# A change to a kernel

A Trainium2 kernel in raw Bass. Each change is traced through the code before it is run; then its result is given, and at the end why.

## The inputs

From the reference program:

~~~python
kernel_name = 'mk_decoder_preln_d1_seqx_r8_06d996'
~~~

The reference program's inputs, by name, type and shape:

~~~text
x: float32 [4, 256, 256]
ctx_1024: float32 [4, 256, 128]
L0_attn_Wq: float32 [256, 256]
L0_attn_Wk: float32 [256, 256]
L0_attn_Wv: float32 [256, 256]
L0_attn_Wo: float32 [256, 256]
L0_xattn_Wq: float32 [128, 128]
L0_xattn_bq: float32 [128]
L0_xattn_Wk: float32 [128, 128]
L0_xattn_bk: float32 [128]
L0_ffn_router_w: float32 [256, 64]
L0_ffn_router_bias: float32 [64]
L0_ffn_wg: float32 [64, 256, 64]
L0_ffn_wu: float32 [64, 256, 64]
L0_ffn_wd: float32 [64, 64, 256]
L0_ffn_swg: float32 [2, 256, 256]
L0_ffn_swu: float32 [2, 256, 256]
L0_ffn_swd: float32 [2, 256, 256]
~~~

## The kernel

This version passes the check below. Parts that the changes do not touch are left out, as marked.

~~~python
from contextlib import ExitStack
import concourse.bass as bass
from concourse import mybir
P = 128
ALU = mybir.AluOpType
ACT = mybir.ActivationFunctionType
F32 = mybir.dt.float32
BF16 = mybir.dt.bfloat16
I32 = mybir.dt.int32
U32 = mybir.dt.uint32
AX = mybir.AxisListType
HEADS = 16
EPS = 1e-5
TOP = 4
MASKED = -1e30
PARTS = 6
MISC_BANKS = 4
GROUP = 8
Y_SLOTS = 4
PT_SLOTS = 8
ROW_SLOTS = TOP
SKIPPED = 8192
def stage_order(batches):
    last = batches - 1
    order = [("ln1_stats", 0), ("ln1_apply", 0), ("x_turn", 0), ("qk", 0, 0), ("stack_parts", 0, 0), ("qk", 0, 1), ("stack_parts", 0, 1),
             ("x_weights",)]
    for k in range(batches + 1):
        if k >= 1:
            order.append(("m_turn", k - 1))
        if k <= last:
            order += [("stack", k, t, x, half) for t in range(2) for x in range(2) for half in range(2)]
            order.append(("v", k))
        fill = {h: [] for h in range(HEADS)}
        if k < last:
            fill[0] += [("ln1_stats", k + 1)]
            fill[1] += [("ln1_apply", k + 1)]
            fill[3] += [("x_turn", k + 1)]
            fill[5] += [("qk", k + 1, 0)]
            fill[7] += [("stack_parts", k + 1, 0)]
            fill[9] += [("qk", k + 1, 1)]
            fill[11] += [("stack_parts", k + 1, 1)]
        if 1 <= k <= last + 1:
            fill[2] += [("ctx_turn", k - 1)]
            fill[4] += [("ctx_qk", k - 1)]
            fill[6] += [("energy", k - 1)]
            fill[8] += [("energy_exp", k - 1)]
            fill[12] += [("att_turn", k - 1)]
        if k >= 3:
            fill[0] += [("choose", k - 3)]
        if k >= 2:
            fill[0] += [("o_back", k - 2, 0)]
            fill[1] += [("o_back", k - 2, 1)]
            fill[3] += [("o_turn", k - 2)]
            fill[5] += [("wo", k - 2), ("ln2_stats", k - 2)]
            fill[7] += [("ln2_apply", k - 2), ("ln2_turn", k - 2)]
            fill[9] += [("xattn", k - 2), ("ln3_stats", k - 2)]
            fill[11] += [("ln3_apply", k - 2), ("ln3_turn", k - 2)]
            fill[14] += [("router", k - 2)]
        for h in range(HEADS):
            if k <= last:
                order.append(("scores", k, h))
            if k >= 1:
                order.append(("probs", k - 1, h))
                if h % 2 == 1:
                    order.append(("causal", k - 1, h // 2))
                if h % 4 == 1 and h > 4:
                    order.append(("pv", k - 1, h // 4 - 1))
            order += fill[h]
        if k <= last:
            order.append(("m_parts", k))
        if k >= 1:
            order.append(("pv", k - 1, HEADS // 4 - 1))
    b = last
    order += [("choose", b - 1), ("o_back", b, 0), ("o_back", b, 1), ("o_turn", b), ("wo", b), ("ln2_stats", b), ("ln2_apply", b), ("sh_up", 0), ("ln2_turn", b),
              ("xattn", b), ("ln3_stats", b), ("ln3_apply", b), ("sh_up", 1), ("ln3_turn", b), ("router", b), ("sh_up", 2), ("choose", b),
              ("rank",), ("starts",), ("tiles",), ("positions",)]
    order += [("rows", 0), ("sh_up", 3), ("rows", 1)] + [("sh_down", T) for T in range(4)] + [("rows", 2)]
    for j in range(4):
        order += [("sh_up", 4 + j), ("rows", 3 + j)]
    order += [("rows", 7)] + [("sh_down", T) for T in range(4, 8)]
    return order
IN_MISC = ("x_weights", "x_turn", "qk", "v", "m_turn", "ctx_turn", "ctx_qk", "stack", "energy", "att_turn",
           "o_back", "o_turn", "wo", "ln2_turn", "xattn", "ln3_turn", "router", "pv", "sh_down", "rank", "starts", "tiles")
def decoder_layer(nc, x, ctx, wq, wk, wv, wo, xwq, xbq, xwk, xbk, rw, rb, wg, wu, wd, swg, swu, swd, out):
    B, S, D = x.shape
    C = ctx.shape[2]
    E, _, F = wg.shape
    SH, _, HS = swg.shape
    DK = D // HEADS
    N = B * S
    NT = N // P
    TB = S // P
    DC = D // P
    HC = SH * HS // P
    PAIRS = N * TOP
    MAX_TILES = -(-(PAIRS // P + E) // GROUP) * GROUP
    MIN_LAST = (PAIRS // P - 1) // GROUP
    MAX_LAST = MAX_TILES // GROUP - 1
    ROW = D + 2
    SCALE = float(DK) ** -0.5
    assert TB == 2 and DC == 2 and C == P and HEADS * DK == D and F * 2 == P and D == 2 * P and HC == 4
    ORDER = stage_order(B)
    MISC = {s: i for i, s in enumerate([s for s in ORDER if s[0] in IN_MISC])}
    with ExitStack() as stack:
        def sb(name, shape, dt=F32):
            return stack.enter_context(nc.sbuf_tensor("sb_" + name, shape, dt))
        def sem(name):
            return stack.enter_context(nc.semaphore(name))
        def bank(name):
            return stack.enter_context(nc.psum_tensor("ps_" + name, [P, 512], F32))
# ... lines 111 to 113 left out
        rows_dram = nc.dram_tensor("rows_scratch", (PAIRS + P, ROW), F32, kind="Internal").ap()
        y_dram = nc.dram_tensor("y_scratch", (PAIRS, D), F32, kind="Internal").ap()
        shared_region = sb("attention_or_down", [P, E * D])
        at = [0]
        def part(words):
            at[0] += words
            return shared_region[:, at[0] - words:at[0]]
# ... lines 121 to 133 left out
        xres = sb("xres", [P, NT, D])
        flat = sb("flat", [P, NT, D])
# ... lines 136 to 139 left out
        chosen = sb("chosen", [P, NT, TOP, E], BF16)
        o_t = sb("o_t", [P, 4, S])
        tok = sb("tok", [P, TB, D])
        feat = sb("feat", [P, DC, S])
# ... lines 144 to 149 left out
        ctx_qk = early[:, 1536:2048].rearrange("p (x t) -> p x t", x=2)
        att = early[:, 2048:2560].rearrange("p (t n) -> p t n", t=TB)
# ... lines 152 to 166 left out
        before = sb("before", [E, E])
# ... lines 168 to 170 left out
        iota_p = sb("iota_p", [P, 1])
        neg_half = sb("neg_half", [P, 2])
        pair_info = sb("pair_info", [P, NT * TOP, 2])
        bn = sb("bn", [P, TB, 6])
        mv = sb("mv", [P, TB, 2])
        rstd = sb("rstd", [P, 2])
        m_raw = sb("m_raw", [P, HEADS, 3])
        m_neg = sb("m_neg", [P, TB, HEADS])
        m_rest = sb("m_rest", [P, TB, HEADS])
        m_part = sb("m_part", [P, TB, 3, HEADS], BF16)
        m_t = sb("m_t", [3 * HEADS, S], BF16)
        o_rec = sb("o_rec", [P, HEADS])
        e_max = sb("e_max", [P, 4])
        e_sum = sb("e_sum", [P, 4])
        logits = sb("logits", [P, TB, E])
        biased = sb("biased", [P, TB, E])
        expd = sb("expd", [P, TB, E])
# ... lines 188 to 192 left out
        top_s = sb("top_s", [P, TB, TOP])
# ... lines 194 to 202 left out
        penalty = sb("penalty", [P, MAX_TILES])
        tile_i = sb("tile_i", [P, 2 * MAX_TILES + 1], I32)
        pos_i = sb("pos_i", [P, NT * TOP], I32)
        prod = tok[:, :, :].rearrange("p t (k e) -> p t k e", k=TOP)
        pos_f = sb("pos_f", [P, NT * TOP])
        row_in = early[:, 0:GROUP * ROW].rearrange("p (s r) -> p s r", s=GROUP)
        y_out = o_flat[:, 0:Y_SLOTS * D].rearrange("p (s n) -> p s n", s=Y_SLOTS)
# ... lines 210 to 231 left out
             "emax_ok", "esum_ok", "att_ok", "attt_ok", "res_ok", "flatt_ok", "logits_ok", "expd_ok", "chose_ok", "info_ok"))
        (up_full, sil_ok, hid_ok, down_done, count_ok, span_ok, tiles_ok, pos_ok, iota_ok, xwt_ok) = map(sem, (
            "up_full", "sil_ok", "hid_ok", "down_done", "count_ok", "span_ok", "tiles_ok", "pos_ok", "iota_ok", "xwt_ok"))
        rows_filled = sem("rows_filled")
        row_sent = [sem(f"row_sent{i}") for i in range(ROW_SLOTS)]
        row_here = [sem(f"row_here{i}") for i in range(GROUP)]
        y_sent = [sem(f"y_sent{i}") for i in range(Y_SLOTS)]
# ... lines 239 to 242 left out
        def misc_take(eng, s):
            i = MISC[s]
            if i >= MISC_BANKS:
                eng.wait_ge(misc_free[i % MISC_BANKS], i // MISC_BANKS)
            return misc[i % MISC_BANKS]
        def misc_wait(eng, s):
            i = MISC[s]
            eng.wait_ge(misc_full[i % MISC_BANKS], i // MISC_BANKS + 1)
            return misc[i % MISC_BANKS]
        def full(s):
            return misc_full[MISC[s] % MISC_BANKS]
        def free(s):
            return misc_free[MISC[s] % MISC_BANKS]
        def as_bf16(b):
            return b[:, :].bitcast(BF16)
        def key_blocks(blocks, h):
            v = blocks.rearrange("p (a c) -> p a c", a=3)
            return (v[:, 1::-1, :], v[:, 2, :]) if h % 2 == 0 else (v[:, 1:3, :], v[:, 0, :])
        block = stack.enter_context(nc.Block())
        NG = HEADS // 4
        @block.sync
        def _(sp):
            for b in range(B):
                sp.dma_start(xres[:, b * TB:(b + 1) * TB, :], x[b].rearrange("(t p) d -> p t d", p=P)).then_inc(x_in[b], 16)
                if b == 0:
                    for i, w in enumerate((wq, wk, wv)):
# ... lines 269 to 281 left out
            def load_experts(n):
                nonlocal loads
                for e0, i, w in late[loads:loads + n]:
                    sp.dma_start(gate_up[:, e0:e0 + 8, i, :], w[e0:e0 + 8].rearrange("e (p c) f -> p e (c f)", p=P)).then_inc(gu_in, 16)
                loads += n
# ... lines 287 to 308 left out
            def load_rows(j, i):
                first = nc.sync.value_load(tile_i[0:1, bass.ds(i + MAX_TILES, 1)], min_val=0, max_val=PAIRS)
                if not isinstance(i, int):
                    sp.wait_ge(turned, i - GROUP + 1)
                    sp.wait_ge(pair_here, i - GROUP + 1)
                sp.dma_start(row_in[:, j, :], rows_dram[bass.ds(first, P), :]).then_inc(row_here[j], 16)
# ... lines 315 to 330 left out
        def _(pe):
            def turn(dst, src, idm, s, last):
                ins = pe.transpose(dst, src, idm)
                if last:
                    ins.then_inc(full(s), 1)
            def turn_feat(s, src):
                b = misc_take(pe, s)
                for c in range(DC):
                    for t in range(TB):
                        turn(b[:, (c * TB + t) * P:(c * TB + t + 1) * P], src[:, t, c * P:(c + 1) * P], ident[:, :], s,
                             c == DC - 1 and t == TB - 1)
            pe.wait_ge(ident_ok, 1)
            for s in ORDER:
# ... lines 344 to 379 left out
                elif stage == "scores":
# ... lines 381 to 388 left out
                    R = PARTS * DK
# ... lines 390 to 399 left out
                elif stage == "probs":
# ... lines 401 to 407 left out
                    R = PARTS * DK + 3
# ... lines 409 to 488 left out
                elif stage == "router":
# ... lines 490 to 494 left out
                    for t in range(TB):
                        T = k * TB + t
# ... lines 497 to 516 left out
                elif stage == "sh_down":
                    T, = a
# ... lines 519 to 543 left out
                elif stage == "tiles":
                    pe.wait_ge(span_ok, 2)
                    b = misc_take(pe, s)
                    M = MAX_TILES
# ... lines 548 to 561 left out
            def read_expert(j, i):
                nc.tensor.reg_load(expert[j], tile_i[0:1, bass.ds(i, 1)])
            def expert_of(j):
                return nc.tensor.snap(expert[j], min_val=0, max_val=E - 1)
            def turn_rows(q, j, i):
                pe.wait_ge(row_here[j], q * 16 + 16)
                rows = row_in[:, j, 0:D].rearrange("p (m c) -> p c m", c=DC)
                pe.transpose(xt_b[j % 2][:, 0:P], rows[:, 0, :], ident[:, :])
                pe.transpose(xt_b[j % 2][:, P:2 * P], rows[:, 1, :], ident[:, :]).then_inc(turned, 1)
            def gate_and_up(j, i):
                e = expert_of(j)
                pe.wait_ge(xt_here, i + 1)
                b = gu_b[j % 2]
                for c in range(DC):
                    ins = pe.matmul(b[:, 0:2 * F], xt_in[:, j % 2, c, :], gate_up[:, bass.ds(e, 1), :, c * F:(c + 1) * F],
                                    start=c == 0, stop=c == DC - 1)
                ins.then_inc(gu_done, 1)
            def turn_h(j, i):
                here = i + 1 if isinstance(i, int) else nc.tensor.to_reg(i + 1)
                pe.wait_ge(tiles_ok, 1)
                pe.wait_ge(h_here, here)
                pe.transpose(ht_b[j % 2][0:F, 0:P], h_in[:, j % 2, :], ident[:, :]).then_inc(h_turned, 1)
            def down(j, i):
                e = expert_of(j)
                pe.wait_ge(ht_here, i + 1)
                if not isinstance(i, int) or i >= 2:
                    pe.wait_ge(y_here, i - 1)
                pe.matmul(y_b[j % 2][:, 0:D], ht_in[:, j % 2, :], down_w[:, bass.ds(e, 1), :], start=True, stop=True).then_inc(y_done, 1)
# ... lines 590 to 614 left out
        def _(eng):
            A = nc.scalar
            def load_context(b_):
                eng.dma_start(ctx_sb, ctx[b_].rearrange("(t p) c -> p t c", p=P)).then_inc(ctx_in, 16)
            load_context(0)
            for s in ORDER:
                stage, a = s[0], s[1:]
                if stage == "x_weights":
                    b = misc_wait(eng, s)
                    A.copy(x_wt[:, :, :], b[:, 0:2 * C].rearrange("p (x c) -> p x c", x=2)).then_inc(xwt_ok, 1)
                    eng.wait_ge(xwt_ok, 1)
# ... lines 626 to 671 left out
                elif stage == "probs":
# ... lines 673 to 675 left out
                    if n >= PT_SLOTS:
                        eng.wait_ge(pv_done, (n - PT_SLOTS) // 4 + 1)
                    A.activation(pt[:, h % PT_SLOTS, :], prob_banks[n % 2][:, 0:3 * P], ACT.Exp, scale=SCALE).then_inc(probs_used, 1)
                elif stage == "pv":
                    k, g = a
                    b = misc_wait(eng, s)
                    eng.sem_inc(pv_done, 1)
                    if g == 0 and k >= 1:
                        misc_wait(eng, ("o_back", k - 1, 1))
                    A.copy(o_t[:, g, :], b[:, 0:S]).then_inc(ot_ok, 1)
                    eng.wait_ge(ot_ok, NG * k + g + 1)
                    eng.sem_inc(free(s), 1)
                elif stage in ("o_turn", "ln2_turn"):
                    k, = a
                    b = misc_wait(eng, s)
                    n = 2 * k + (stage == "ln2_turn") + 1
                    if n >= 2:
                        misc_wait(eng, ("wo", k) if stage == "ln2_turn" else ("xattn", k - 1))
                    A.copy(feat[:, :, :], b[:, :].rearrange("p (c t) -> p c t", c=DC)).then_inc(feat_ok, 1)
                    eng.wait_ge(feat_ok, n)
                    eng.sem_inc(free(s), 1)
                elif stage == "ctx_turn":
                    k, = a
                    b = misc_wait(eng, s)
                    if k >= 1:
                        misc_wait(eng, ("ctx_qk", k - 1))
                    A.copy(ctx_t, b[:, 0:S]).then_inc(ctxt_ok, 1)
                    eng.wait_ge(ctxt_ok, k + 1)
# ... lines 704 to 706 left out
                elif stage == "ctx_qk":
# ... lines 708 to 711 left out
                    if k >= 1:
                        misc_wait(eng, ("energy", k - 1))
                    A.activation(ctx_qk[:, 0, :], b[:, 0:S], ACT.Identity, bias=x_bias[:, 0:1])
                    A.activation(ctx_qk[:, 1, :], b[:, S:2 * S], ACT.Identity, bias=x_bias[:, 1:2]).then_inc(ctxqk_ok, 1)
                    eng.wait_ge(ctxqk_ok, k + 1)
                    eng.sem_inc(free(s), 1)
                elif stage == "energy_exp":
                    k, = a
                    eng.wait_ge(emax_ok, k + 1)
                    b = misc_wait(eng, ("energy", k))
                    if k >= 1:
                        misc_wait(eng, ("att_turn", k - 1))
                    for t in range(TB):
                        ins = A.activation(att[:, t, :], b[:, t * S:(t + 1) * S], ACT.Exp, bias=e_max[:, 2 + t:3 + t],
                                           accum_out=e_sum[:, t:t + 1])
                    ins.then_inc(esum_ok, 1)
                    eng.wait_ge(esum_ok, k + 1)
                    eng.sem_inc(free(("energy", k)), 1)
                elif stage == "att_turn":
                    k, = a
                    b = misc_wait(eng, s)
                    if k >= 2:
                        misc_wait(eng, ("xattn", k - 2))
                    A.copy(att_t[:, k % 2, :, :], b[:, :].rearrange("p (c m) -> p c m", c=DC)).then_inc(attt_ok, 1)
                    eng.wait_ge(attt_ok, k + 1)
# ... lines 737 to 743 left out
                elif stage == "router":
                    k, = a
                    eng.wait_ge(logits_ok, k + 1)
                    if k >= 1:
                        eng.wait_ge(chose_ok, k)
                    for t in range(TB):
                        ins = A.activation(expd[:, t, :], logits[:, t, :], ACT.Exp, bias=r_max[:, t:t + 1], accum_out=r_sum[:, t:t + 1])
                    ins.then_inc(expd_ok, 1)
                elif stage == "sh_up":
                    i, = a
# ... lines 754 to 758 left out
                elif stage == "rows":
                    T, = a
                    if T == 0:
                        eng.wait_ge(info_ok, B)
                        misc_wait(eng, ("xattn", B - 1))
                    for slot in range(TOP):
                        if T >= 1:
                            eng.wait_ge(row_sent[slot], 16 * T)
                        A.copy(row_out[:, slot, 0:D], flat[:, T, :])
                        A.copy(row_out[:, slot, D:ROW], pair_info[:, T * TOP + slot, :]).then_inc(rows_filled, 1)
            eng.wait_ge(tiles_ok, 1)
            last = nc.scalar.value_load(tile_i[0:1, 2 * MAX_TILES:2 * MAX_TILES + 1], min_val=MIN_LAST, max_val=MAX_LAST)
            groups = last + 1
            gu_b, y_b = prob_banks, misc[2:4]
            SENT = 16 * GROUP // Y_SLOTS
            def silu(j, i):
                eng.wait_ge(gu_done, i + 1)
                if not isinstance(i, int) or i >= 2:
                    eng.wait_ge(h_here, i - 1)
                A.activation(sil_in[:, j % 2, :], gu_b[j % 2][:, 0:F], ACT.Silu).then_inc(sil_here, 1)
            def weigh(q, j, i):
                eng.wait_ge(y_done, i + 1)
                if not isinstance(i, int) or i >= Y_SLOTS:
                    eng.wait_ge(y_sent[j % Y_SLOTS], q * SENT + j // Y_SLOTS * 16)
                A.activation(y_out[:, j % Y_SLOTS, :], y_b[j % 2][:, 0:D], ACT.Copy, scale=pair_w[:, j:j + 1]).then_inc(y_here, 1)
            for j in range(1, GROUP):
                silu(j - 1, j - 1)
# ... lines 786 to 800 left out
        def _(eng):
            V = nc.vector
            steps = [0]
            def then(ins):
                steps[0] += 1
                ins.then_inc(dve, 1)
                eng.wait_ge(dve, steps[0])
            def stats(k, b_):
                for t in range(TB):
                    ins = V.bn_stats(bn[:, t, :], xres[:, b_ * TB + t, :])
                then(ins)
                for t in range(TB):
                    ins = V.bn_aggr(mv[:, t, :], bn[:, t, :])
                then(ins)
                V.tensor_scalar(mv[:, :, 1], mv[:, :, 1], EPS, None, ALU.add).then_inc(var_ok, 1)
            norm = [0]
            def apply(b_, dst, done):
                norm[0] += 1
                eng.wait_ge(rstd_ok, norm[0])
                for t in range(TB):
                    ins = V.tensor_scalar(dst[:, t, :], xres[:, b_ * TB + t, :], mv[:, t, 0:1], rstd[:, t:t + 1],
                                          ALU.subtract, ALU.mult)
                ins.then_inc(done, 1)
            res = [0]
            for s in ORDER:
                stage, a = s[0], s[1:]
                if stage in ("ln1_stats", "ln2_stats", "ln3_stats"):
                    k, = a
                    if stage == "ln1_stats":
                        eng.wait_ge(x_in[k], 16)
                    stats(stage, k)
                elif stage == "ln1_apply":
                    k, = a
                    apply(k, flat[:, k * TB:(k + 1) * TB, :], ln1_ok)
                elif stage == "ln2_apply":
                    apply(a[0], tok, tok_ok)
                elif stage == "ln3_apply":
                    k, = a
                    apply(k, flat[:, k * TB:(k + 1) * TB, :], ln1_ok)
                elif stage == "qk":
                    k, t = a
                    n = 2 * k + t
                    eng.wait_ge(part1_ok, n + 1)
                    b = misc_wait(eng, s)
                    if n >= 1:
                        eng.wait_ge(stk3_ok, n)
                    V.tensor_tensor(rest, b[:, :], part1, ALU.subtract).then_inc(rest_ok, 1)
                    eng.wait_ge(rest_ok, n + 1)
                    eng.sem_inc(free(s), 1)
# ... lines 850 to 857 left out
                    def three(v):
                        return v.unsqueeze(2).to_broadcast([P, HEADS, 3, DK])
                    def two(v):
                        return v.unsqueeze(2).to_broadcast([P, HEADS, 2, DK])
# ... lines 862 to 884 left out
                elif stage == "m_parts":
                    k, = a
                    eng.wait_ge(scores_used, HEADS * (k + 1))
                    if k >= 1:
                        misc_wait(eng, ("m_turn", k - 1))
                    V.tensor_scalar(m_neg[:, 0, :], m_raw[:, :, 2], -1.0, None, ALU.mult)
                    then(V.tensor_tensor(m_neg[:, 1, :], m_raw[:, :, 0], m_raw[:, :, 1], ALU.max))
                    then(V.tensor_scalar(m_neg[:, 1, :], m_neg[:, 1, :], -1.0, None, ALU.mult))
                    then(V.tensor_copy(m_part[:, :, 0, :], m_neg[:, :, :]))
                    then(V.tensor_tensor(m_rest[:, :, :], m_neg[:, :, :], m_part[:, :, 0, :], ALU.subtract))
                    then(V.tensor_copy(m_part[:, :, 1, :], m_rest[:, :, :]))
                    V.tensor_tensor(m_part[:, :, 2, :], m_rest[:, :, :], m_part[:, :, 1, :], ALU.subtract).then_inc(m_part_ok, 1)
                elif stage == "o_back":
                    k, t = a
                    b = misc_wait(eng, s)
                    heads = b[:, :].rearrange("p (h j) -> p h j", j=32)
                    if t == 0 and k >= 1:
                        misc_wait(eng, ("ln2_turn", k - 1))
                    then(V.reciprocal(o_rec[:, :], heads[:, :, DK]))
                    ins = V.tensor_tensor(tok[:, t, :].rearrange("p (h d) -> p h d", h=HEADS), heads[:, :, 0:DK],
# ... lines 905 to 915 left out
                elif stage == "energy":
                    k, = a
                    b = misc_wait(eng, s)
                    then(V.reduce_max(e_max[:, 0:2], b[:, :].rearrange("p (t n) -> p t n", t=TB), AX.X))
                    V.tensor_scalar(e_max[:, 2:4], e_max[:, 0:2], -1.0, None, ALU.mult).then_inc(emax_ok, 1)
                elif stage == "att_turn":
                    k, = a
                    eng.wait_ge(esum_ok, k + 1)
                    then(V.reciprocal(e_sum[:, 2:4], e_sum[:, 0:2]))
                    for t in range(TB):
                        ins = V.tensor_scalar(att[:, t, :], att[:, t, :], e_sum[:, 2 + t:3 + t], None, ALU.mult)
                    ins.then_inc(att_ok, 1)
                elif stage == "router":
                    k, = a
                    b = misc_wait(eng, s)
# ... lines 931 to 934 left out
                    then(V.reduce_max(r_max[:, :], logits[:, :, :], AX.X))
                    V.tensor_scalar(r_max[:, :], r_max[:, :], -1.0, None, ALU.mult).then_inc(logits_ok, 1)
                    then(V.tensor_tensor(biased[:, :, :], logits[:, :, :], r_bias[:, :].unsqueeze(1).to_broadcast([P, TB, E]), ALU.add))
                    for t in range(TB):
# ... lines 939 to 941 left out
                        ins = V.max_index(top_i[:, t, :], top8[:, t, :], biased[:, t, :])
                    then(ins)
                    then(V.tensor_copy(top_f[:, :, :], top_i[:, :, :]))
                elif stage == "choose":
                    k, = a
                    T0 = k * TB
                    eng.wait_ge(iota_ok, 1)
                    for t in range(TB):
                        ins = V.tensor_tensor(chosen[:, T0 + t, :, :], iota_e[:, :].unsqueeze(1).to_broadcast([P, TOP, E]),
                                              top_f[:, t, 0:TOP].unsqueeze(2).to_broadcast([P, TOP, E]), ALU.is_equal)
                    then(ins)
                    for t in range(TB):
                        with nc.allow_low_precision(reason="sums of at most four ones"):
                            V.reduce_sum(chose[:, T0 + t, :], chosen[:, T0 + t, :, :].rearrange("p k e -> p e k"), AX.X)
                    eng.wait_ge(expd_ok, k + 1)
                    misc_wait(eng, ("ln2_turn", k))
                    for t in range(TB):
                        ins = V.tensor_tensor(prod[:, t], chosen[:, T0 + t, :, :], expd[:, t, :].unsqueeze(1).to_broadcast([P, TOP, E]), ALU.mult)
                    then(ins)
                    V.reduce_sum(top_s[:, :, :], prod, AX.X)
                    then(V.reciprocal(r_sum[:, :], r_sum[:, :]))
                    then(V.tensor_tensor(top_s[:, :, :], top_s[:, :, :], r_sum[:, :].unsqueeze(2).to_broadcast([P, TB, TOP]), ALU.mult))
                    then(V.reduce_sum(top_sum[:, :], top_s[:, :, :], AX.X))
# ... lines 965 to 969 left out
                elif stage == "sh_up":
# ... lines 971 to 975 left out
                    b = (score_banks, prob_banks)[i % 2][1]
                    V.tensor_tensor(hid[:, j, :], b[:, :], sil[:, i % 2, :], ALU.mult).then_inc(hid_ok, 1)
                elif stage == "sh_down":
                    T, = a
# ... lines 980 to 1012 left out
                elif stage == "tiles":
                    M = MAX_TILES
# ... lines 1015 to 1037 left out
            def take_rows(q, j, i):
                eng.wait_ge(row_here[j], q * 16 + 16)
                if not isinstance(i, int):
                    eng.wait_ge(y_sent[j % Y_SLOTS], q * (16 * GROUP // Y_SLOTS) + 16 * (j // Y_SLOTS - 1))
                V.tensor_copy(pair_w[:, j:j + 1], row_in[:, j, D + 1:D + 2])
                V.tensor_tensor(pair_i[:, j:j + 1], row_in[:, j, D:D + 1], penalty[:, bass.ds(i, 1)], ALU.add).then_inc(pair_here, 1)
            def keep_turned(j, i):
                eng.wait_ge(turned, i + 1)
                V.tensor_copy(xt_in[:, j % 2, :, :], xt_b[j % 2][:, 0:2 * P].rearrange("p (c t) -> p c t", c=DC)).then_inc(xt_here, 1)
            def hidden(j, i):
                eng.wait_ge(sil_here, i + 1)
                V.tensor_tensor(h_in[:, j % 2, :], gu_b[j % 2][:, F:2 * F], sil_in[:, j % 2, :], ALU.mult).then_inc(h_here, 1)
            def keep_h(j, i):
                eng.wait_ge(h_turned, i + 1)
                if not isinstance(i, int) or i >= 2:
                    eng.wait_ge(y_done, i - 1)
                V.tensor_copy(ht_in[:, j % 2, :], ht_b[j % 2][0:F, 0:P]).then_inc(ht_here, 1)
# ... lines 1055 to 1072 left out
            for T in range(NT):
                eng.wait_ge(y_loaded[T], 16)
                then(V.tensor_tensor(y_back[:, T, 0:2, :], y_back[:, T, 0:2, :], y_back[:, T, 2:4, :], ALU.add))
                then(V.tensor_tensor(y_back[:, T, 0, :], y_back[:, T, 0, :], y_back[:, T, 1, :], ALU.add))
                V.tensor_tensor(xres[:, T, :], xres[:, T, :], y_back[:, T, 0, :], ALU.add).then_inc(sum_ok, 1)
        @block.gpsimd
        def _(eng):
            G = nc.gpsimd
            steps = [0]
            def then(ins):
                steps[0] += 1
                ins.then_inc(pool, 1)
                eng.wait_ge(pool, steps[0])
# ... lines 1086 to 1090 left out
            def constants():
                G.memset(mask_b[:, :, :], 0.0)
                G.memset(ones[:, :], 1.0)
                G.memset(ones_b[:, :], 1.0)
                then(G.tensor_copy(ident_b[:, :], ident[:, :]))
                for v in v_ones:
                    then(G.memset(v[:, :, :, DK:32], 1.0))
                for st in stacks:
                    then(G.memset(st[96:99, 1, :, :], 1.0))
                then(G.memset(iota_p[:, :], 0.0))
                G.affine_select(out=mask_b[:, :, :], in_=mask_b[:, :, :], pattern=[[0, 2], [-1, P]], compare_op=ALU.is_ge, fill=MASKED, base=0,
                                channel_multiplier=1)
                then(G.affine_select(out=before_b[:, :], in_=ones_b[:, :], pattern=[[1, P]], compare_op=ALU.is_gt, fill=0.0, base=0,
                                     channel_multiplier=-1))
                G.affine_select(out=before[:, :], in_=ones[0:E, 0:E], pattern=[[1, E]], compare_op=ALU.is_gt, fill=0.0, base=0, channel_multiplier=-1)
                then(G.affine_select(out=upto[:, :], in_=ones[0:E, 0:E], pattern=[[1, E]], compare_op=ALU.is_ge, fill=0.0, base=0,
                                     channel_multiplier=-1))
                eng.sem_inc(consts, 1)
            def iotas():
                G.iota(iota_e[:, :], pattern=[[1, E]], base=0, channel_multiplier=0, allow_small_or_imprecise_dtypes=True)
                G.iota(iota_t[:, :], pattern=[[1, MAX_TILES]], base=0, channel_multiplier=0, allow_small_or_imprecise_dtypes=True)
                G.iota(iota_p[:, :], pattern=[[0, 1]], base=0, channel_multiplier=1, allow_small_or_imprecise_dtypes=True)
                then(G.iota(pair_info[:, :, 0].rearrange("p (t k) -> p t k", t=NT), pattern=[[P * TOP, NT], [1, TOP]], base=0,
                            channel_multiplier=TOP, allow_small_or_imprecise_dtypes=True))
                eng.sem_inc(iota_ok, 1)
            norm = 0
            for s in ORDER:
                stage, a = s[0], s[1:]
                if stage in ("ln1_stats", "ln2_stats", "ln3_stats"):
                    norm += 1
                    eng.wait_ge(var_ok, norm)
                    G.tensor_tensor(rstd[:, :], mv[:, :, 1], neg_half[:, :], ALU.pow).then_inc(rstd_ok, 1)
                    if norm == 1:
                        constants()
                        iotas()
                elif stage == "qk":
# ... lines 1127 to 1132 left out
                    p2 = part2.rearrange("p (x h d) -> p x h d", x=2, h=HEADS)
                    G.tensor_tensor(stk[t][:, 0, :, 4, :], r_[:, 0], p2[:, 0], ALU.subtract)
                    G.tensor_tensor(stk[t][:, 1, :, 0, :], r_[:, 1], p2[:, 1], ALU.subtract).then_inc(stk3_ok, 1)
                elif stage == "causal":
                    k, i = a
                    eng.wait_ge(probs_used, k * HEADS + 2 * i + 2)
                    lo = (2 * i) % PT_SLOTS
# ... lines 1140 to 1151 left out
            def send(j, i):
                here = i + 1 if isinstance(i, int) else nc.gpsimd.to_reg(i + 1)
                eng.wait_ge(pos_ok, 1)
                eng.wait_ge(y_here, here)
                G.indirect_dma_start(y_dram, bass.IndirectOffsetOnAxis(pair_i[:, j:j + 1], 0), y_out[:, j % Y_SLOTS, :], None,
                                     bounds_check=bound, oob_is_err=False).then_inc(y_sent[j % Y_SLOTS], 16)
# ... lines 1158 to 1162 left out
_INS = ['x', 'ctx_1024', 'L0_attn_Wq', 'L0_attn_Wk', 'L0_attn_Wv', 'L0_attn_Wo', 'L0_xattn_Wq', 'L0_xattn_bq', 'L0_xattn_Wk',
        'L0_xattn_bk', 'L0_ffn_router_w', 'L0_ffn_router_bias', 'L0_ffn_wg', 'L0_ffn_wu', 'L0_ffn_wd', 'L0_ffn_swg', 'L0_ffn_swu',
        'L0_ffn_swd']
def kernel(**inputs):
# ... lines 1167 to 1171 left out
    for name in _INS:
        a = np.ascontiguousarray(inputs[name])
        arrays[f"in_{name}"] = a
        args.append(nc.dram_tensor(f"in_{name}", a.shape, mybir.dt.from_np(a.dtype), kind="ExternalInput").ap())
    args.append(nc.dram_tensor("out_0", arrays["in_x"].shape, F32, kind="ExternalOutput").ap())
# ... lines 1177 to 1180 left out
~~~

## The check

Each version is built for the chip and then run in the instruction-level simulator with its race detector on. The run must end, and the outputs must be finite and agree with the reference within bounds. A version can fail by a data race, a semaphore race, a deadlock, NaN or inf, wrong values, a read of memory that it has not written, or a refusal by the build. The simulator fills memory that was never written with NaN and refuses most reads of bytes that still belong to an earlier tile.

## Change 1, to the kernel above

~~~diff
--- before.py
+++ after.py
@@ -27,35 +27,55 @@
     for k in range(batches + 1):
         if k >= 1:
             order.append(("m_turn", k - 1))
+        if k >= 2:
+            order += [("o_back", k - 2, 0), ("o_back", k - 2, 1)]
         if k <= last:
             order += [("stack", k, t, x, half) for t in range(2) for x in range(2) for half in range(2)]
             order.append(("v", k))
         fill = {h: [] for h in range(HEADS)}
+        def at(h, *stages):
+            fill[h] += stages
+        if k >= 2:
+            at(0, ("o_turn", k - 2))
         if k < last:
-            fill[0] += [("ln1_stats", k + 1)]
-            fill[1] += [("ln1_apply", k + 1)]
-            fill[3] += [("x_turn", k + 1)]
-            fill[5] += [("qk", k + 1, 0)]
-            fill[7] += [("stack_parts", k + 1, 0)]
-            fill[9] += [("qk", k + 1, 1)]
-            fill[11] += [("stack_parts", k + 1, 1)]
+            at(0, ("ln1_stats", k + 1))
         if 1 <= k <= last + 1:
-            fill[2] += [("ctx_turn", k - 1)]
-            fill[4] += [("ctx_qk", k - 1)]
-            fill[6] += [("energy", k - 1)]
-            fill[8] += [("energy_exp", k - 1)]
-            fill[12] += [("att_turn", k - 1)]
-        if k >= 3:
-            fill[0] += [("choose", k - 3)]
+            at(1, ("ctx_turn", k - 1))
         if k >= 2:
-            fill[0] += [("o_back", k - 2, 0)]
-            fill[1] += [("o_back", k - 2, 1)]
-            fill[3] += [("o_turn", k - 2)]
-            fill[5] += [("wo", k - 2), ("ln2_stats", k - 2)]
-            fill[7] += [("ln2_apply", k - 2), ("ln2_turn", k - 2)]
-            fill[9] += [("xattn", k - 2), ("ln3_stats", k - 2)]
-            fill[11] += [("ln3_apply", k - 2), ("ln3_turn", k - 2)]
-            fill[14] += [("router", k - 2)]
+            at(2, ("wo", k - 2), ("ln2_stats", k - 2))
+        if k < last:
+            at(2, ("ln1_apply", k + 1))
+        if 1 <= k <= last + 1:
+            at(3, ("ctx_qk", k - 1))
+        if k < last:
+            at(4, ("x_turn", k + 1))
+        if k >= 2:
+            at(5, ("ln2_apply", k - 2))
+            at(6, ("ln2_turn", k - 2))
+        if k < last:
+            at(6, ("qk", k + 1, 0))
+        if 1 <= k <= last + 1:
+            at(7, ("energy", k - 1))
+        if k < last:
+            at(8, ("stack_parts", k + 1, 0))
+        if k >= 2:
+            at(8, ("xattn", k - 2), ("ln3_stats", k - 2))
+        if 1 <= k <= last + 1:
+            at(9, ("energy_exp", k - 1))
+        if k < last:
+            at(10, ("qk", k + 1, 1))
+        if k >= 2:
+            at(11, ("ln3_apply", k - 2))
+            at(12, ("ln3_turn", k - 2))
+        if 1 <= k <= last + 1:
+            at(11, ("att_scale", k - 1))
+        if k < last:
+            at(12, ("stack_parts", k + 1, 1))
+        if 1 <= k <= last + 1:
+            at(13, ("att_turn", k - 1))
+        if k >= 2:
+            at(14, ("router", k - 2))
+            at(15, ("hot", k - 2))
         for h in range(HEADS):
             if k <= last:
                 order.append(("scores", k, h))
@@ -68,12 +88,14 @@
             order += fill[h]
         if k <= last:
             order.append(("m_parts", k))
+        if k >= 2:
+            order.append(("choose", k - 2))
         if k >= 1:
             order.append(("pv", k - 1, HEADS // 4 - 1))
     b = last
-    order += [("choose", b - 1), ("o_back", b, 0), ("o_back", b, 1), ("o_turn", b), ("wo", b), ("ln2_stats", b), ("ln2_apply", b), ("sh_up", 0), ("ln2_turn", b),
-              ("xattn", b), ("ln3_stats", b), ("ln3_apply", b), ("sh_up", 1), ("ln3_turn", b), ("router", b), ("sh_up", 2), ("choose", b),
-              ("rank",), ("starts",), ("tiles",), ("positions",)]
+    order += [("o_back", b, 0), ("o_back", b, 1), ("o_turn", b), ("wo", b), ("ln2_stats", b), ("ln2_apply", b), ("sh_up", 0), ("ln2_turn", b),
+              ("xattn", b), ("ln3_stats", b), ("ln3_apply", b), ("sh_up", 1), ("ln3_turn", b), ("router", b), ("hot", b), ("sh_up", 2),
+              ("choose", b), ("rank",), ("starts",), ("tiles",), ("positions",)]
     order += [("rows", 0), ("sh_up", 3), ("rows", 1)] + [("sh_down", T) for T in range(4)] + [("rows", 2)]
     for j in range(4):
         order += [("sh_up", 4 + j), ("rows", 3 + j)]
@@ -100,6 +122,7 @@
     SCALE = float(DK) ** -0.5
     assert TB == 2 and DC == 2 and C == P and HEADS * DK == D and F * 2 == P and D == 2 * P and HC == 4
     ORDER = stage_order(B)
+    NORM = {s[0][:3] + str(s[1]): i for i, s in enumerate([s for s in ORDER if s[0].endswith("_stats")])}
     MISC = {s: i for i, s in enumerate([s for s in ORDER if s[0] in IN_MISC])}
     with ExitStack() as stack:
         def sb(name, shape, dt=F32):
@@ -171,11 +194,12 @@
         iota_p = sb("iota_p", [P, 1])
         neg_half = sb("neg_half", [P, 2])
         pair_info = sb("pair_info", [P, NT * TOP, 2])
-        bn = sb("bn", [P, TB, 6])
-        mv = sb("mv", [P, TB, 2])
-        rstd = sb("rstd", [P, 2])
+        bn = sb("bn", [P, 3, TB, 6])
+        mv = sb("mv", [P, 3, TB, 2])
+        rstd = sb("rstd", [P, 3, TB])
+        shift = sb("shift", [P, 3, TB])
         m_raw = sb("m_raw", [P, HEADS, 3])
-        m_neg = sb("m_neg", [P, TB, HEADS])
+        m_max = sb("m_max", [P, TB, HEADS])
         m_rest = sb("m_rest", [P, TB, HEADS])
         m_part = sb("m_part", [P, TB, 3, HEADS], BF16)
         m_t = sb("m_t", [3 * HEADS, S], BF16)
@@ -203,6 +227,7 @@
         penalty = sb("penalty", [P, MAX_TILES])
         tile_i = sb("tile_i", [P, 2 * MAX_TILES + 1], I32)
         pos_i = sb("pos_i", [P, NT * TOP], I32)
+        exp_hot = feat[:, :, :].rearrange("p c t -> p (c t)").rearrange("p (t k e) -> p t k e", t=TB, k=TOP)
         prod = tok[:, :, :].rearrange("p t (k e) -> p t k e", k=TOP)
         pos_f = sb("pos_f", [P, NT * TOP])
         row_in = early[:, 0:GROUP * ROW].rearrange("p (s r) -> p s r", s=GROUP)
@@ -232,6 +257,7 @@
              "emax_ok", "esum_ok", "att_ok", "attt_ok", "res_ok", "flatt_ok", "logits_ok", "expd_ok", "chose_ok", "info_ok"))
         (up_full, sil_ok, hid_ok, down_done, count_ok, span_ok, tiles_ok, pos_ok, iota_ok, xwt_ok) = map(sem, (
             "up_full", "sil_ok", "hid_ok", "down_done", "count_ok", "span_ok", "tiles_ok", "pos_ok", "iota_ok", "xwt_ok"))
+        erec_ok, hot_ok, exp_hot_ok = map(sem, ("erec_ok", "hot_ok", "exp_hot_ok"))
         rows_filled = sem("rows_filled")
         row_sent = [sem(f"row_sent{i}") for i in range(ROW_SLOTS)]
         row_here = [sem(f"row_here{i}") for i in range(GROUP)]
@@ -619,6 +645,15 @@
             load_context(0)
             for s in ORDER:
                 stage, a = s[0], s[1:]
+                if stage in ("ln1_apply", "ln2_apply", "ln3_apply"):
+                    k, = a
+                    kind = int(stage[2]) - 1
+                    eng.wait_ge(rstd_ok, NORM[stage[:3] + str(k)] + 1)
+                    dst, done = (tok, tok_ok) if kind == 1 else (flat[:, k * TB:(k + 1) * TB, :], ln1_ok)
+                    for t in range(TB):
+                        ins = A.activation(dst[:, t, :], xres[:, k * TB + t, :], ACT.Identity, bias=shift[:, kind, t:t + 1],
+                                           scale=rstd[:, kind, t:t + 1])
+                    ins.then_inc(done, 1)
                 if stage == "x_weights":
                     b = misc_wait(eng, s)
                     A.copy(x_wt[:, :, :], b[:, 0:2 * C].rearrange("p (x c) -> p x c", x=2)).then_inc(xwt_ok, 1)
@@ -691,6 +726,8 @@
                     n = 2 * k + (stage == "ln2_turn") + 1
                     if n >= 2:
                         misc_wait(eng, ("wo", k) if stage == "ln2_turn" else ("xattn", k - 1))
+                    if stage == "o_turn" and k >= 1:
+                        eng.wait_ge(chose_ok, k)
                     A.copy(feat[:, :, :], b[:, :].rearrange("p (c t) -> p c t", c=DC)).then_inc(feat_ok, 1)
                     eng.wait_ge(feat_ok, n)
                     eng.sem_inc(free(s), 1)
@@ -727,6 +764,12 @@
                     ins.then_inc(esum_ok, 1)
                     eng.wait_ge(esum_ok, k + 1)
                     eng.sem_inc(free(("energy", k)), 1)
+                elif stage == "att_scale":
+                    k, = a
+                    eng.wait_ge(erec_ok, k + 1)
+                    for t in range(TB):
+                        ins = A.activation(att[:, t, :], att[:, t, :], ACT.Copy, scale=e_sum[:, 2 + t:3 + t])
+                    ins.then_inc(att_ok, 1)
                 elif stage == "att_turn":
                     k, = a
                     b = misc_wait(eng, s)
@@ -805,38 +848,21 @@
                 steps[0] += 1
                 ins.then_inc(dve, 1)
                 eng.wait_ge(dve, steps[0])
-            def stats(k, b_):
+            def stats(kind, k):
                 for t in range(TB):
-                    ins = V.bn_stats(bn[:, t, :], xres[:, b_ * TB + t, :])
+                    ins = V.bn_stats(bn[:, kind, t, :], xres[:, k * TB + t, :])
                 then(ins)
                 for t in range(TB):
-                    ins = V.bn_aggr(mv[:, t, :], bn[:, t, :])
+                    ins = V.bn_aggr(mv[:, kind, t, :], bn[:, kind, t, :])
                 then(ins)
-                V.tensor_scalar(mv[:, :, 1], mv[:, :, 1], EPS, None, ALU.add).then_inc(var_ok, 1)
-            norm = [0]
-            def apply(b_, dst, done):
-                norm[0] += 1
-                eng.wait_ge(rstd_ok, norm[0])
-                for t in range(TB):
-                    ins = V.tensor_scalar(dst[:, t, :], xres[:, b_ * TB + t, :], mv[:, t, 0:1], rstd[:, t:t + 1],
-                                          ALU.subtract, ALU.mult)
-                ins.then_inc(done, 1)
-            res = [0]
+                V.tensor_scalar(mv[:, kind, :, 1], mv[:, kind, :, 1], EPS, None, ALU.add).then_inc(var_ok, 1)
             for s in ORDER:
                 stage, a = s[0], s[1:]
                 if stage in ("ln1_stats", "ln2_stats", "ln3_stats"):
                     k, = a
                     if stage == "ln1_stats":
                         eng.wait_ge(x_in[k], 16)
-                    stats(stage, k)
-                elif stage == "ln1_apply":
-                    k, = a
-                    apply(k, flat[:, k * TB:(k + 1) * TB, :], ln1_ok)
-                elif stage == "ln2_apply":
-                    apply(a[0], tok, tok_ok)
-                elif stage == "ln3_apply":
-                    k, = a
-                    apply(k, flat[:, k * TB:(k + 1) * TB, :], ln1_ok)
+                    stats(int(stage[2]) - 1, k)
                 elif stage == "qk":
                     k, t = a
                     n = 2 * k + t
@@ -887,11 +913,10 @@
                     eng.wait_ge(scores_used, HEADS * (k + 1))
                     if k >= 1:
                         misc_wait(eng, ("m_turn", k - 1))
-                    V.tensor_scalar(m_neg[:, 0, :], m_raw[:, :, 2], -1.0, None, ALU.mult)
-                    then(V.tensor_tensor(m_neg[:, 1, :], m_raw[:, :, 0], m_raw[:, :, 1], ALU.max))
-                    then(V.tensor_scalar(m_neg[:, 1, :], m_neg[:, 1, :], -1.0, None, ALU.mult))
-                    then(V.tensor_copy(m_part[:, :, 0, :], m_neg[:, :, :]))
-                    then(V.tensor_tensor(m_rest[:, :, :], m_neg[:, :, :], m_part[:, :, 0, :], ALU.subtract))
+                    V.tensor_copy(m_max[:, 0, :], m_raw[:, :, 2])
+                    then(V.tensor_tensor(m_max[:, 1, :], m_raw[:, :, 0], m_raw[:, :, 1], ALU.max))
+                    then(V.tensor_copy(m_part[:, :, 0, :], m_max[:, :, :]))
+                    then(V.tensor_tensor(m_rest[:, :, :], m_max[:, :, :], m_part[:, :, 0, :], ALU.subtract))
                     then(V.tensor_copy(m_part[:, :, 1, :], m_rest[:, :, :]))
                     V.tensor_tensor(m_part[:, :, 2, :], m_rest[:, :, :], m_part[:, :, 1, :], ALU.subtract).then_inc(m_part_ok, 1)
                 elif stage == "o_back":
@@ -918,13 +943,10 @@
                     b = misc_wait(eng, s)
                     then(V.reduce_max(e_max[:, 0:2], b[:, :].rearrange("p (t n) -> p t n", t=TB), AX.X))
                     V.tensor_scalar(e_max[:, 2:4], e_max[:, 0:2], -1.0, None, ALU.mult).then_inc(emax_ok, 1)
-                elif stage == "att_turn":
+                elif stage == "att_scale":
                     k, = a
                     eng.wait_ge(esum_ok, k + 1)
-                    then(V.reciprocal(e_sum[:, 2:4], e_sum[:, 0:2]))
-                    for t in range(TB):
-                        ins = V.tensor_scalar(att[:, t, :], att[:, t, :], e_sum[:, 2 + t:3 + t], None, ALU.mult)
-                    ins.then_inc(att_ok, 1)
+                    V.reciprocal(e_sum[:, 2:4], e_sum[:, 0:2]).then_inc(erec_ok, 1)
                 elif stage == "router":
                     k, = a
                     b = misc_wait(eng, s)
@@ -942,7 +964,7 @@
                         ins = V.max_index(top_i[:, t, :], top8[:, t, :], biased[:, t, :])
                     then(ins)
                     then(V.tensor_copy(top_f[:, :, :], top_i[:, :, :]))
-                elif stage == "choose":
+                elif stage == "hot":
                     k, = a
                     T0 = k * TB
                     eng.wait_ge(iota_ok, 1)
@@ -950,15 +972,15 @@
                         ins = V.tensor_tensor(chosen[:, T0 + t, :, :], iota_e[:, :].unsqueeze(1).to_broadcast([P, TOP, E]),
                                               top_f[:, t, 0:TOP].unsqueeze(2).to_broadcast([P, TOP, E]), ALU.is_equal)
                     then(ins)
+                    eng.sem_inc(hot_ok, 1)
+                elif stage == "choose":
+                    k, = a
+                    T0 = k * TB
                     for t in range(TB):
                         with nc.allow_low_precision(reason="sums of at most four ones"):
                             V.reduce_sum(chose[:, T0 + t, :], chosen[:, T0 + t, :, :].rearrange("p k e -> p e k"), AX.X)
-                    eng.wait_ge(expd_ok, k + 1)
-                    misc_wait(eng, ("ln2_turn", k))
-                    for t in range(TB):
-                        ins = V.tensor_tensor(prod[:, t], chosen[:, T0 + t, :, :], expd[:, t, :].unsqueeze(1).to_broadcast([P, TOP, E]), ALU.mult)
-                    then(ins)
-                    V.reduce_sum(top_s[:, :, :], prod, AX.X)
+                    eng.wait_ge(exp_hot_ok, k + 1)
+                    V.reduce_sum(top_s[:, :, :], exp_hot, AX.X)
                     then(V.reciprocal(r_sum[:, :], r_sum[:, :]))
                     then(V.tensor_tensor(top_s[:, :, :], top_s[:, :, :], r_sum[:, :].unsqueeze(2).to_broadcast([P, TB, TOP]), ALU.mult))
                     then(V.reduce_sum(top_sum[:, :], top_s[:, :, :], AX.X))
@@ -1096,7 +1118,7 @@
                 for v in v_ones:
                     then(G.memset(v[:, :, :, DK:32], 1.0))
                 for st in stacks:
-                    then(G.memset(st[96:99, 1, :, :], 1.0))
+                    then(G.memset(st[96:99, 1, :, :], -1.0))
                 then(G.memset(iota_p[:, :], 0.0))
                 G.affine_select(out=mask_b[:, :, :], in_=mask_b[:, :, :], pattern=[[0, 2], [-1, P]], compare_op=ALU.is_ge, fill=MASKED, base=0,
                                 channel_multiplier=1)
@@ -1118,8 +1140,11 @@
                 stage, a = s[0], s[1:]
                 if stage in ("ln1_stats", "ln2_stats", "ln3_stats"):
                     norm += 1
+                    kind = int(stage[2]) - 1
                     eng.wait_ge(var_ok, norm)
-                    G.tensor_tensor(rstd[:, :], mv[:, :, 1], neg_half[:, :], ALU.pow).then_inc(rstd_ok, 1)
+                    then(G.tensor_tensor(rstd[:, kind, :], mv[:, kind, :, 1], neg_half[:, :], ALU.pow))
+                    G.scalar_tensor_tensor(out=shift[:, kind, :], in0=mv[:, kind, :, 0], scalar=-1.0, in1=rstd[:, kind, :], op0=ALU.mult,
+                                           op1=ALU.mult).then_inc(rstd_ok, 1)
                     if norm == 1:
                         constants()
                         iotas()
@@ -1133,6 +1158,15 @@
                     p2 = part2.rearrange("p (x h d) -> p x h d", x=2, h=HEADS)
                     G.tensor_tensor(stk[t][:, 0, :, 4, :], r_[:, 0], p2[:, 0], ALU.subtract)
                     G.tensor_tensor(stk[t][:, 1, :, 0, :], r_[:, 1], p2[:, 1], ALU.subtract).then_inc(stk3_ok, 1)
+                elif stage == "hot":
+                    k, = a
+                    T0 = k * TB
+                    misc_wait(eng, ("xattn", k))
+                    eng.wait_ge(expd_ok, k + 1)
+                    eng.wait_ge(hot_ok, k + 1)
+                    for t in range(TB):
+                        ins = G.tensor_tensor(exp_hot[:, t], chosen[:, T0 + t, :, :], expd[:, t, :].unsqueeze(1).to_broadcast([P, TOP, E]), ALU.mult)
+                    ins.then_inc(exp_hot_ok, 1)
                 elif stage == "causal":
                     k, i = a
                     eng.wait_ge(probs_used, k * HEADS + 2 * i + 2)
~~~

### Trace

1. Hunks in order.
 - `stage_order`: `o_back` moves ahead of `stack`; fills are respaced; `att_scale` and `hot` are new stages; `choose` moves to the end of its iteration.
 - `NORM` maps each layernorm to its index among the `_stats` stages.
 - `bn`, `mv`, `rstd` gain an axis of 3; `shift` is new; `m_neg` becomes `m_max`.
 - `exp_hot` is a view of `feat`; `erec_ok`, `hot_ok`, `exp_hot_ok` are new semaphores.
 - Scalar queue: layernorm applies, a `chose_ok` wait in `o_turn`, and `att_scale`.
 - Vector queue: `apply` and `res` go, `m_parts` loses its negation, `att_scale` keeps only the reciprocal, `choose` splits.
 - GpSimd queue: stack ones become -1.0, `shift` is computed, `hot` multiplies into `exp_hot`.

2. Names and shapes. The nested `at` in `stage_order` and `at = [0]` in `decoder_layer` are in different functions. `s[0][:3] + str(s[1])` gives "ln10", "ln21"; the lookup `stage[:3] + str(k)` gives the same keys. `exp_hot` needs TB*TOP*E = 8E words; `feat` has 2*256 = 512, so E = 64, the size that `prod` also needs from the 512 words of `tok`. SBUF growth is 96 + 32 + 16 + 24 = 168 bytes before padding, which is small.

3. Does the layernorm order match across engines? Vector, GpSimd and Scalar all walk `ORDER`. GpSimd waits `var_ok` at `norm`; Scalar waits `rstd_ok` at `NORM + 1`. First trip: ln1 of batch 0 has index 0, so the wait is 1, met by the first `shift` instruction. That increment comes after `then(...)` on `rstd`, so both `rstd` and `shift` are written. The result is x*rstd - mean*rstd, the same value as before up to rounding.

4. Vector no longer waits `rstd_ok`; can `bn_aggr` overwrite `mv` while GpSimd still reads it? For ln1 of batch 1, Vector has already run `qk` (0,0), with `misc_wait(eng, s)`. That bank is filled from the turned `flat`, whose `ln1_ok` came after Scalar's `rstd_ok` wait. For ln2, `o_back` with k >= 1 waits `("ln2_turn", k - 1)`, which consumes the earlier apply. For ln3, Vector's `router` of the previous batch waits its bank, downstream of `ln3_turn`. The next `var_ok` therefore also orders GpSimd's rewrite of `rstd` and `shift` after Scalar's reads. The suspicion closes in all three kinds.

5. Does Scalar's read of `xres` race with Vector's later residual add? The `xattn` bank needs `feat` from `ln2_turn`, and that turn needs `tok` from `ln2_apply`; Vector's add waits the bank. The `wo` add follows `x_turn` and `qk` of that batch by a whole iteration. Reads by `ln3_apply` precede `ln3_turn`, whose descendant `router` Vector waits before the tail additions.

6. `tok`: Vector writes it in `o_back`, PE turns it, Scalar rewrites it in `ln2_apply`. Scalar's `o_turn` stage ran `misc_wait(eng, s)` first, so PE has read `tok`. The next `o_back` waits `ln2_turn`. Increments of `tok_ok` from two engines are thus ordered by the same chain. The exact PE wait counts are left out, but the relative order of these stages is unchanged. For `ln1_ok`, each trip still has ln1 of k+1 before ln3 of k-2.

7. `feat` as `exp_hot`: GpSimd `hot` waits `("xattn", k)`, so PE's last read of `feat` is complete; it also waits `expd_ok` and `hot_ok`, the latter after Vector's `then(ins)` on `chosen`. Vector `choose` waits `exp_hot_ok` k+1. The next writer is `o_turn` of k+1, which has `eng.wait_ge(chose_ok, k)` with its own k: batch 1 waits 1. The increment of `chose_ok` is left out; the existing Scalar wait before overwriting `expd` and `r_sum` uses the same one-per-batch count. For the reuse of `expd`, that wait is now reached after `choose` has waited for GpSimd's read.

8. Do these waits cycle? For k = 2: `router` 0 at head 14, `hot` 0 at 15, `choose` 0 after `m_parts`; `o_turn` 1 comes in trip 3. Every wait points backward in `ORDER`. In trip last+1, `choose` of last-1 is inside the loop; in the tail `hot` b precedes `choose` b. The removed tail `choose` is not lost.

9. `att_scale`: Scalar's `energy_exp` waits its own `esum_ok` before reading `att` again. Vector waits `esum_ok`, then increments `erec_ok`; Scalar waits it and scales with a [P,1] operand, as `weigh` also does. A later `energy_exp` rewrites `e_sum` after that `erec_ok` wait and rewrites `att` after waiting `att_turn`. Vector's next reciprocal waits an `esum_ok` issued after the earlier scale on Scalar's strict FIFO, which the Trainium skill's PSUM page states. Vector's rewrite of `e_max` follows its earlier `esum_ok` wait.

10. Misc banks: `att_scale` and `hot` are not in `IN_MISC`. `energy` at 7 is freed at 9; in a middle trip the following takes are `xattn` 8, `pv` 9, `qk` 10, then `ln3_turn` 12 reuses the bank, after head 9. `o_back` has its `o_t` from the previous trip's final `pv`, and Scalar's `pv` g = 0 still waits a prior `o_back`. The bodies of `m_turn` and `stack` are left out; no printed wait makes the move circular.

11. Sign of the maxima: `m_part` now splits +max, and rows 96:99 hold -1.0. The product contributes -max exactly as ones times -max did, and -1.0 is exact in BF16. The scores use R = 96, which excludes those rows; `probs` uses 99. All printed `m_neg` uses are renamed.

12. Legality: GpSimd's new operands are all SBUF, so the PSUM ban on the Trainium skill's PSUM page is not touched. `scalar_tensor_tensor` on GpSimd has matching [P,2] operands; the Trainium skill does not list that form there. `chosen` BF16 times `expd` F32 keeps the earlier shapes. Whether `res` is used in left-out Vector lines cannot be settled.

13. Forecast: no fault follows from the printed lines. The riskiest new access is GpSimd writing `feat`; `misc_wait(eng, ("xattn", k))` closes its start and `eng.wait_ge(chose_ok, k)` in `o_turn` its end. The version is expected to pass, with residual doubt over left-out counts, the builder's acceptance of the new GpSimd operation, and `res`.

Verdict before the run: it passes the check (chance of passing: 85 in 100).

### Result

The version was refused by the build.

~~~text
ValueError: I-4690: Engine Pool is invalid for TensorScalarPtr instruction. Must be DVE. A scalar_tensor_tensor runs only on the Vector engine (DVE), and the compiler refuses the program. Use nc.vector.scalar_tensor_tensor
  line 1211, in kernel: decoder_layer(nc, *args)
  line 1100, in decoder_layer: @block.gpsimd
  line 1146, in _: G.scalar_tensor_tensor(out=shift[:, kind, :], in0=mv[:, kind, :, 0], scalar=-1.0, in1=rstd[:, kind, :], op0=ALU.mult,
~~~

## Trying a fix

Step 13 left the builder's acceptance of the new GpSimd operation in doubt; this is that refusal. Line 1146, `G.scalar_tensor_tensor` into `shift`, becomes a TensorScalarPtr on Pool, which must be DVE. A repair must negate the mean on Vector, leaving GpSimd one `tensor_tensor`.

~~~diff
--- before.py
+++ after.py
@@ -856,4 +856,5 @@
                     ins = V.bn_aggr(mv[:, kind, t, :], bn[:, kind, t, :])
                 then(ins)
+                V.tensor_scalar(mv[:, kind, :, 0], mv[:, kind, :, 0], -1.0, None, ALU.mult)
                 V.tensor_scalar(mv[:, kind, :, 1], mv[:, kind, :, 1], EPS, None, ALU.add).then_inc(var_ok, 1)
             for s in ORDER:
@@ -1144,6 +1145,5 @@
                     eng.wait_ge(var_ok, norm)
                     then(G.tensor_tensor(rstd[:, kind, :], mv[:, kind, :, 1], neg_half[:, :], ALU.pow))
-                    G.scalar_tensor_tensor(out=shift[:, kind, :], in0=mv[:, kind, :, 0], scalar=-1.0, in1=rstd[:, kind, :], op0=ALU.mult,
-                                           op1=ALU.mult).then_inc(rstd_ok, 1)
+                    G.tensor_tensor(shift[:, kind, :], mv[:, kind, :, 0], rstd[:, kind, :], ALU.mult).then_inc(rstd_ok, 1)
                     if norm == 1:
                         constants()
~~~

GpSimd keeps only `tensor_tensor`, which it already uses. Vector negates column 0 after the `then` on `bn_aggr` and before the instruction that raises `var_ok`, so no count changes and `shift` is still -mean*rstd. The Vector block was traced before the refusal, so `res` and `m_neg` are not missing there. The remaining risk is a race in the reordered stages or in `feat`, never yet simulated; it weighs moderately. Chance of passing: 77 in 100.

The patched version passed the check.

The pass confirms that the refused instruction was the fault, and no second one shows; the patched version was not run on a chip. The patch cures the fault and keeps the change, except that the mean is negated on Vector instead of on GpSimd. "A repair must negate the mean on Vector" is too strong: a `G.memset` constant of -1.0 and a second `tensor_tensor` could keep it on GpSimd. "GpSimd keeps only `tensor_tensor`" holds for the layernorm arithmetic only.

## Why change 1 failed

The rule comes from the message: a `scalar_tensor_tensor` runs only on the Vector engine. The refusal concerns the engine, so shapes, values and order play no part. Before the change, GpSimd computed only `rstd` for the layernorms, with `tensor_tensor`, and Vector's `apply` subtracted the mean itself, so no such instruction stood on that queue.

On a chip. The build refuses this version, so no program exists and nothing reaches a chip.

The trace in hindsight. Step 12 went wrong. It let the operand memory and the [P,2] shapes stand for legality. Whether the engine accepts the instruction was never decided, and step 13 left it as residual doubt under a forecast of a pass.

The printed evidence was a warning, not a proof. The printed GpSimd compute calls before the change are `tensor_tensor`, `tensor_copy`, `memset`, `iota` and `affine_select`; no `scalar_tensor_tensor` appears among them. Someone who knew the builder's engine rule could decide the case from the call itself.

Step 3's arithmetic, x*rstd - mean*rstd, agrees with what the patched version computes. Step 13's other doubts, over the left-out counts and `res`, came to nothing in the run of the patched version.

To carry over. When a change adds an instruction form that its engine's queue did not use before, settle whether that engine accepts the form before tracing order; `scalar_tensor_tensor` belongs on Vector, and SBUF operands of matching shape do not make it legal on GpSimd.
